# Reworking the last tile's split tail in the output phase: which PSUM banks and SBUF tiles its halves use

A Trainium2 kernel in raw Bass, reviewed for correctness before it was run.

## The reference

~~~python
import numpy as np
import jax
import jax.numpy as jnp
def _softmax(x, axis=-1):
    return jax.nn.softmax(x, axis=axis)
def _gelu(x):
    return jax.nn.gelu(x, approximate=True)
def _silu(x):
    return jax.nn.silu(x)
def _sigmoid(x):
    return jax.nn.sigmoid(x)
def _layernorm(x, axis=-1, eps=1e-05):
    m = jnp.mean(x, axis=axis, keepdims=True)
    v = jnp.var(x, axis=axis, keepdims=True)
    return (x - m) / jnp.sqrt(v + eps)
def _scatter_add(tgt, idx, src, axis=0):
    return tgt.at[idx].add(src)
def _segment_sum(src, seg, n):
    return jax.ops.segment_sum(src, seg, n)
kernel_name = 'mk_flamingo_gated_d1_seqx_r2_e78606'
def setup_inputs(seed: int=0):
    np.random.seed(seed)
    _w = jnp.asarray
    def _rec_inputs():
        import jax
        import jax.numpy as jnp
        _rk = jax.random.key(seed)
        x = -0.0005207 + 1.001 * jax.random.normal(jax.random.fold_in(_rk, 1), (2, 1024, 512), jnp.float32)
        _lenS = 1024 - jax.random.randint(jax.random.fold_in(_rk, 7), (2,), 0, max(1, 1024 // 4) + 1, jnp.int32)
        _lenS2 = 2048 - jax.random.randint(jax.random.fold_in(_rk, 8), (2,), 0, max(1, 2048 // 4) + 1, jnp.int32)
        _ctx_1024P = jax.random.normal(jax.random.fold_in(_rk, 11), (2, 16, 512), jnp.float32)
        _ctx_1024c = jax.random.dirichlet(jax.random.fold_in(_rk, 511), 0.3 * jnp.ones((16,), jnp.float32), (2, 2048))
        _ctx_1024t = jnp.einsum('bsk,bkd->bsd', _ctx_1024c, _ctx_1024P)
        _ctx_1024t = _ctx_1024t * jax.lax.rsqrt(jnp.mean(jnp.square(_ctx_1024t)) + 1e-12) * 0.953939
        ctx_1024 = -1.52775e-05 + 0.999936 * (_ctx_1024t + 0.3 * jax.random.normal(jax.random.fold_in(_rk, 611), (2, 2048, 512), jnp.float32))
        _g = jax.random.normal(jax.random.fold_in(_rk, 9001), (2, 1), jnp.float32)
        _g = jnp.sign(_g) * jnp.maximum(jnp.abs(_g), 1.0) + (_g == 0) * 1.0
        g_xattn = _g[0]
        g_ffn = _g[1]
        return (x, ctx_1024, g_xattn, g_ffn)
    x, ctx_1024, g_xattn, g_ffn = _rec_inputs()
    def _L0_xattn_setup():
        import jax, jax.numpy as jnp
        import numpy as np
        DIM = 512
        HEADS = 16
        DHEAD = 64
        INNER = HEADS * DHEAD
        EPS = 1e-05
        def layer_norm(x, g, b):
            mu = jnp.mean(x, axis=-1, keepdims=True)
            var = jnp.mean(jnp.square(x - mu), axis=-1, keepdims=True)
            return (x - mu) * jax.lax.rsqrt(var + EPS) * g + b
        def apply_rope(x, cos, sin):
            d2 = x.shape[-1] // 2
            x1, x2 = (x[..., :d2], x[..., d2:])
            return jnp.concatenate([x1 * cos - x2 * sin, x2 * cos + x1 * sin], axis=-1)
        key = jax.random.key(seed)
        ks = jax.random.split(key, 10)
        B, N, S = (8, 128, 2048)
        latents = jax.random.normal(ks[0], (B, N, DIM), dtype=jnp.float32)
        context = jax.random.normal(ks[1], (B, S, DIM), dtype=jnp.float32)
        cos = jax.random.uniform(ks[2], (S, DHEAD // 2), dtype=jnp.float32)
        sin = jax.random.uniform(ks[3], (S, DHEAD // 2), dtype=jnp.float32)
        init = lambda k, shp, fan_in: jax.random.normal(k, shp, dtype=jnp.float32) / np.sqrt(fan_in)
        return {'latents': latents, 'context': context, 'cos': cos, 'sin': sin, 'ln_lat_g': jnp.ones((DIM,), jnp.float32), 'ln_lat_b': jnp.zeros((DIM,), jnp.float32), 'ln_ctx_g': jnp.ones((DIM,), jnp.float32), 'ln_ctx_b': jnp.zeros((DIM,), jnp.float32), 'Wq': init(ks[4], (DIM, INNER), DIM), 'Wkv': init(ks[5], (DIM, 2 * INNER), DIM), 'Wo': init(ks[6], (INNER, DIM), INNER), 'bo': jnp.zeros((DIM,), jnp.float32)}
    _L0_xattn_all = _L0_xattn_setup()
    _L0_xattn_in = {k: v for k, v in _L0_xattn_all.items() if k in ('cos', 'sin', 'ln_lat_g', 'ln_lat_b', 'ln_ctx_g', 'ln_ctx_b', 'Wq', 'Wkv', 'Wo', 'bo')}
    del _L0_xattn_all
    def _L0_ffn_setup():
        import jax, jax.numpy as jnp
        import numpy as np
        INT8_MAX = 127.0
        def _absmax_scale(x, axes):
            amax = jnp.max(jnp.abs(x), axis=axes, keepdims=True)
            return jnp.maximum(amax, 1e-12) / INT8_MAX
        key = jax.random.key(seed)
        k1, k2 = jax.random.split(key)
        lhs = jax.random.normal(k1, (4, 4096, 512), dtype=jnp.float32)
        rhs = jax.random.normal(k2, (512, 512), dtype=jnp.float32)
        return {'lhs': lhs, 'rhs': rhs}
    _L0_ffn_all = _L0_ffn_setup()
    _L0_ffn_in = {k: v for k, v in _L0_ffn_all.items() if k in ('rhs',)}
    del _L0_ffn_all
    return {'x': x, 'ctx_1024': ctx_1024, 'g_xattn': g_xattn, 'g_ffn': g_ffn, 'L0_xattn_cos': _L0_xattn_in['cos'], 'L0_xattn_sin': _L0_xattn_in['sin'], 'L0_xattn_ln_lat_g': _L0_xattn_in['ln_lat_g'], 'L0_xattn_ln_lat_b': _L0_xattn_in['ln_lat_b'], 'L0_xattn_ln_ctx_g': _L0_xattn_in['ln_ctx_g'], 'L0_xattn_ln_ctx_b': _L0_xattn_in['ln_ctx_b'], 'L0_xattn_Wq': _L0_xattn_in['Wq'], 'L0_xattn_Wkv': _L0_xattn_in['Wkv'], 'L0_xattn_Wo': _L0_xattn_in['Wo'], 'L0_xattn_bo': _L0_xattn_in['bo'], 'L0_ffn_rhs': _L0_ffn_in['rhs']}
def reference(x, ctx_1024, g_xattn, g_ffn, L0_xattn_cos, L0_xattn_sin, L0_xattn_ln_lat_g, L0_xattn_ln_lat_b, L0_xattn_ln_ctx_g, L0_xattn_ln_ctx_b, L0_xattn_Wq, L0_xattn_Wkv, L0_xattn_Wo, L0_xattn_bo, L0_ffn_rhs):
    import jax
    import jax.numpy as jnp
    def _L0_xattn_ref(latents, context, cos, sin, ln_lat_g, ln_lat_b, ln_ctx_g, ln_ctx_b, Wq, Wkv, Wo, bo):
        import jax, jax.numpy as jnp
        import numpy as np
        DIM = 512
        HEADS = 16
        DHEAD = 64
        INNER = HEADS * DHEAD
        EPS = 1e-05
        def layer_norm(x, g, b):
            mu = jnp.mean(x, axis=-1, keepdims=True)
            var = jnp.mean(jnp.square(x - mu), axis=-1, keepdims=True)
            return (x - mu) * jax.lax.rsqrt(var + EPS) * g + b
        def apply_rope(x, cos, sin):
            d2 = x.shape[-1] // 2
            x1, x2 = (x[..., :d2], x[..., d2:])
            return jnp.concatenate([x1 * cos - x2 * sin, x2 * cos + x1 * sin], axis=-1)
        b, n, _ = latents.shape
        s = context.shape[1]
        lat = layer_norm(latents, ln_lat_g, ln_lat_b)
        ctx = layer_norm(context, ln_ctx_g, ln_ctx_b)
        q = (lat @ Wq).reshape(b, n, HEADS, DHEAD).transpose(0, 2, 1, 3)
        kv = ctx @ Wkv
        k, v = jnp.split(kv, 2, axis=-1)
        k = k.reshape(b, s, HEADS, DHEAD).transpose(0, 2, 1, 3)
        v = v.reshape(b, s, HEADS, DHEAD).transpose(0, 2, 1, 3)
        k = apply_rope(k, cos[None, None], sin[None, None])
        scale = DHEAD ** (-0.5)
        attn = jnp.einsum('bhnd,bhsd->bhns', q, k) * scale
        attn = jnp.clip(attn, -11.0, 11.0)
        attn = jax.nn.softmax(attn, axis=-1)
        out = jnp.einsum('bhns,bhsd->bhnd', attn, v)
        out = out.transpose(0, 2, 1, 3).reshape(b, n, INNER)
        return out @ Wo + bo
    def _L0_ffn_ref(lhs, rhs):
        import jax, jax.numpy as jnp
        import numpy as np
        INT8_MAX = 127.0
        def _absmax_scale(x, axes):
            amax = jnp.max(jnp.abs(x), axis=axes, keepdims=True)
            return jnp.maximum(amax, 1e-12) / INT8_MAX
        lhs_scale = _absmax_scale(lhs, (2,))
        rhs_scale = _absmax_scale(rhs, (0,))
        q_lhs = jnp.clip(jnp.round(lhs / lhs_scale), -INT8_MAX, INT8_MAX).astype(jnp.int8)
        q_rhs = jnp.clip(jnp.round(rhs / rhs_scale), -INT8_MAX, INT8_MAX).astype(jnp.int8)
        acc = jax.lax.dot_general(q_lhs, q_rhs, (((2,), (0,)), ((), ())), preferred_element_type=jnp.int32)
        return acc.astype(jnp.float32) * lhs_scale * rhs_scale
    x = x + jnp.tanh(g_xattn[0]) * _L0_xattn_ref(_layernorm(x, axis=-1), ctx_1024, L0_xattn_cos, L0_xattn_sin, L0_xattn_ln_lat_g, L0_xattn_ln_lat_b, L0_xattn_ln_ctx_g, L0_xattn_ln_ctx_b, L0_xattn_Wq, L0_xattn_Wkv, L0_xattn_Wo, L0_xattn_bo)
    x = x + jnp.tanh(g_ffn[0]) * _L0_ffn_ref(_layernorm(x, axis=-1), L0_ffn_rhs)
    return x
_drawn_inputs = setup_inputs
def setup_inputs(seed=0):
    import zlib
    import numpy as np
    out = dict(_drawn_inputs(seed))
    spreads = {'L0_xattn_ln_lat_g': (1.0, 0.6),
     'L0_xattn_ln_lat_b': (0.0, 0.544),
     'L0_xattn_ln_ctx_g': (1.0, 0.2),
     'L0_xattn_ln_ctx_b': (0.0, 0.1),
     'L0_xattn_bo': (0.0, 0.1)}
    factors = {'L0_xattn_cos': 6.205, 'L0_xattn_sin': 6.148}
    for name, (base, spread) in spreads.items():
        noise = np.random.default_rng([zlib.crc32(name.encode()), seed]).standard_normal(out[name].shape)
        drawn = base * np.exp(spread * noise) if base else spread * noise
        out[name] = jnp.asarray(drawn.astype(out[name].dtype))
    for name, factor in factors.items():
        out[name] = (out[name] * factor).astype(out[name].dtype)
    return out
~~~

## The kernel before

This version failed with a data race:

~~~text
PsumBankConflict: PSUM bank conflict (core 0): DVE READ(wo_ps) and the earlier PE WRITE(wo_ps) both use PSUM bank 1, partitions 0-31, and nothing orders them: the earlier instruction is PE instruction #6774 and engine DVE is only synchronized with PE instructions through #6766. Two engines may not access one 2048-byte PSUM bank within the same 32-partition quadrant at the same time, reads included and whether or not their bytes overlap (here partitions 0-127 on PE and 0-127 on DVE): the bank is one single-ported RAM per partition and the hardware does not arbitrate. On trn2 the NEFF runs to completion and NRT reports TRAINIUM_NC_ERROR_TYPE_PSUM_COLLISION (NRT_EXEC_COMPLETED_WITH_ERR, code 1004), a colliding read can return corrupted data and a colliding Activation or DVE write is mostly dropped; measured for every pairing of a PE write, an Activation read or write and a DVE read or write in one block, clean across quadrants and across banks. Order the two with a semaphore wait, or put them on different banks. (neuron-cc's scheduler fences such pairs, in a pass concourse does not run; Tile serializes the accesses to each PSUM bank.)
Prior Instruction I-7865 :  PE Matmult out=[dt.float32@wo_ps_set+768:[[1024, 128], [1, 256]]] in=[dt.float32r@wo_hi_set+3840:[[4096, 128], [1, 256]], dt.float32r@o_lo_set+1920:[[2048, 128], [1, 128]]] start_tensor_calc=False stop_tensor_calc=True tile_size=(128, 128) tile_position=(0, 0)  update:S[attended]++1
[cut]
~~~

Parts that the change does not touch are left out, as marked.

~~~python
from contextlib import ExitStack
import concourse.bass as bass
from concourse import mybir
F32 = mybir.dt.float32
F32R = mybir.dt.float32r
BF16 = mybir.dt.bfloat16
ALU = mybir.AluOpType
ACT = mybir.ActivationFunctionType
AX = mybir.AxisListType
P = 128
BATCH = 2
NQ = 1024
NS = 2048
DIM = 512
HEADS = 16
DHEAD = 64
HALF = DHEAD // 2
INNER = HEADS * DHEAD
KT = DIM // P
CH = 512
CT = CH // P
QCH = BATCH * NQ // CH
CCH = BATCH * NS // CH
QUADS = HEADS // 4
PAIRS = HEADS // 2
ALLPAIRS = BATCH * PAIRS
STEPS = NS // P
OT = INNER // P
SUM_ROWS = P // 4
EPS = 1e-5
SCALE = DHEAD**-0.5
CLIP_LOW = 1.670170079024566e-05
CLIP_HIGH = 59874.14171519782
INT8_MAX = 127.0
ROUND = 12582912.0
# ... lines 36 to 52 left out
):
    q_scr = nc.dram_tensor("q_scr", (BATCH, INNER, 2, NQ), F32, kind="Internal").ap()
    k_scr = nc.dram_tensor("k_scr", (BATCH, QUADS, 4, P, NS), F32, kind="Internal").ap()
    v_scr = nc.dram_tensor("v_scr", (BATCH * NS, INNER), F32, kind="Internal").ap()
    sum_scr = nc.dram_tensor("sum_scr", (ALLPAIRS, 2, 4, CH), F32, kind="Internal").ap()
    rec_scr = nc.dram_tensor("rec_scr", (ALLPAIRS, 2, 2, CH), F32, kind="Internal").ap()
    stat_scr = nc.dram_tensor("stat_scr", (2 * CCH, CH), F32, kind="Internal").ap()
    wo_scr = nc.dram_tensor("wo_scr", (2, INNER, DIM), F32, kind="Internal").ap()
    rhs_scr = nc.dram_tensor("rhs_scr", (DIM, DIM), BF16, kind="Internal").ap()
    scale_scr = nc.dram_tensor("scale_scr", (2, DIM), F32, kind="Internal").ap()
    o_scr = nc.dram_tensor("o_scr", (BATCH, INNER, NQ), F32, kind="Internal").ap()
# ... lines 64 to 146 left out
class PairEnds:
# ... lines 148 to 175 left out
    def reciprocals(self, dve, n, half):
# ... lines 177 to 179 left out
        dve.tensor_tensor(late.sum_both[:, half, :, :], late.sum_sq[:, half, 0:2, :], late.sum_sq[:, half, 2:4, :],
                          ALU.add).then_inc(late.sum_joined, 1)
        dve.wait_ge(late.sum_joined, turn + 1)
        if not isinstance(n, int) or n >= 1:
# ... lines 184 to 194 left out
def tools(nc, ctx):
    def sb(name, shape, dt=F32):
        return ctx.enter_context(nc.sbuf_tensor(name, shape, dt))
    def ps(name, shape, dt=F32):
        return ctx.enter_context(nc.psum_tensor(name, shape, dt))
    def sem(name):
        return ctx.enter_context(nc.semaphore(name))
# ... lines 202 to 211 left out
def projections(nc, ctx, x, context, context_t, stat_scr, cos_t, sin_t, affines, wq, wkv, wo, rhs_t, rhs, q_scr, k_scr, v_scr,
# ... lines 213 to 215 left out
    WST = 2
# ... lines 217 to 227 left out
    QSLOT = 4
    WQ_COLS = INNER // 2
# ... lines 230 to 253 left out
    RHS_ROWS = DIM // OT
# ... lines 255 to 279 left out
    CHUNK = (slice(0, CT), moments_made, meanvar_made, std_made, rstd_made, normed)
    SINGLE = [(slice(t, t + 1), front_moments_made, front_meanvar_made, front_std_made, front_rstd_made, front_normed)
              for t in range(CT)]
    WARM_EARLY = 56
    WARM_LATE = 10
# ... lines 285 to 322 left out
    MT = INNER // P
    IN_TURN = [(what, j) for j in range(QUADS) for what in "kv"]
    K_AHEAD = IN_TURN[:5] + [("k", 3), ("v", 2), ("v", 3)]
# ... lines 326 to 340 left out
    def _(sp):
# ... lines 342 to 390 left out
        def store_q(n, m):
# ... lines 392 to 394 left out
            for part, made, t in ((0, q_hi_made, q_hi), (1, q_lo_made, q_lo)):
                sp.wait_ge(made, g + 1)
                sp.dma_start(q_scr[b, m * P:(m + 1) * P, part, c0:c0 + CH],
                             t[:, s, :].bitcast(F32)).then_inc(q_stored[s], 16)
# ... lines 399 to 449 left out
        def store_k(c, quad, b, s0, part):
            s = quad % 2
            made, t = ((k_hi_made, k_hi), (k_lo_made, k_lo))[part]
            sp.wait_ge(made, QUADS * c + quad + 1)
            for half in range(2):
                sp.dma_start(k_scr[b, quad, 2 * part + half, :, bass.ds(s0, CH)],
                             t[:, s, half, :].bitcast(F32)).then_inc(k_stored[s], 16)
        def context_chunk(c, slot, ahead, order=IN_TURN, following=True):
            row, tok2 = sp.snap(2 * c + 2), sp.snap((c + 2) * CH)
            wo_row, rhs_row = [[sp.snap((c + i) * size) for i in (1, 2)] for size in (P, RHS_ROWS)]
# ... lines 460 to 493 left out
        sp.wait_ge(tok_lo_made, QCH + CCH)
        sp.wait_ge(ready.wo_stored, 32 * OT)
        load_pair(sp, 0, 0, 0, 0, 0)
        context_chunk(CCH - 1, 1, False, K_AHEAD, False)
# ... lines 498 to 502 left out
    def _(pool):
        pool.memset(ident[:, :], 0.0).then_inc(consts_set, 1)
        pool.memset(ident_bf[:, :], 0.0).then_inc(consts_set, 1)
        pool.memset(ones[:, :], 1.0).then_inc(consts_set, 1)
        pool.memset(eps_col[:, :], EPS).then_inc(consts_set, 1)
# ... lines 508 to 520 left out
    def _(act):
# ... lines 522 to 524 left out
        def split_weight(w):
            s = w % WST
            act.wait_ge(stage_in[s], 32 * (w // WST + 1))
            dst = wq_hi[:, w, :, :] if w < 2 else wkv_hi[:, w - 2, :]
            act.activation(dst, w_stage[:, s, :], ACT.Copy).then_inc(w_hi_made, 1)
        def sqrt(n, part=CHUNK):
            tiles, _, meanvar_made, std_made, _, _ = part
            twice = isinstance(n, int) and n < QCH
            act.wait_ge(meanvar_made, turns_before(n, part) + 1)
            act.activation(std[:, tiles], meanvar[:, tiles, 1], ACT.Sqrt, bias=(eps_sq if twice else eps_col)[:, 0:1],
                           scale=1.0 + EPS if twice else 1.0).then_inc(std_made, 1)
        def affine(n):
            which = 0 if isinstance(n, int) and n < QCH else 2
            if not isinstance(n, int) or n >= 1:
                act.wait_ge(tok_lo_made, n)
            for k in range(KT):
                act.wait_ge(turned, KT * n + k + 1)
                act.activation(tok[:, k, :], turn_ps[:, k, :], ACT.Identity, bias=gains[:, which + 1, k:k + 1],
                               scale=gains[:, which, k:k + 1]).then_inc(affine_made, 1)
        def sqrt_rows(c, slot):
            act.wait_ge(ctx_aggregated, c + 1)
            act.activation(std[:, :], stat[:, slot, 1, :], ACT.Sqrt, bias=eps_col[:, 0:1]).then_inc(ctx_std_made, 1)
        def affine_columns(c, slot):
            act.wait_ge(scaled, c + 1)
            for k in range(KT):
                act.activation(ctok[slot][:, k, :], ctok[slot][:, k, :], ACT.Identity, bias=gains[:, 3, k:k + 1],
                               scale=gains[:, 2, k:k + 1]).then_inc(affine_made, 1)
        def store_scales():
            act.wait_ge(rhs_inv_made, 1)
# ... lines 554 to 566 left out
        def wo_high(i):
            act.wait_ge(wo_in, 16 * (i + 1))
            if not (isinstance(i, int) and i == 0):
                act.wait_ge(ready.wo_stored, 32 * i)
            act.activation(wo_hi, wo_raw, ACT.Copy).then_inc(wo_hi_made, 1)
        for t in range(1, CT, 2):
            act.dma_start(raw[:, 0, t, :], x[t * P:(t + 1) * P, :]).then_inc(front_in[t], 16)
# ... lines 574 to 584 left out
        for n in range(QCH):
            for m in range(MT):
                g = MT * n + m
                act.wait_ge(q_summed, g + 1)
                if g >= QSLOT:
                    act.wait_ge(q_stored[g % QSLOT], 32 * (g // QSLOT))
                act.activation(q_hi[:, g % QSLOT, :], proj_ps[:, g % 4, :], ACT.Copy).then_inc(q_hi_made, 1)
                if (n, m) == (0, 0):
                    sqrt(1)
# ... lines 594 to 613 left out
        def context_chunk(c, slot, ahead, order=IN_TURN):
            if ahead:
                sqrt_rows(c + 1, 1 - slot)
            for what, j in order:
                if what == "k":
# ... lines 619 to 623 left out
                    if not (isinstance(c, int) and c == 0 and j < 2):
                        act.wait_ge(k_turning, QUADS * c + j - 1)
                    act.activation(k_raw[:, j % 2, :, :], banks(what, j, order), ACT.Copy).then_inc(k_copied, 1)
                    if j == 0 and ahead:
                        wo_high(c + 1)
# ... lines 629 to 632 left out
                if not (isinstance(c, int) and c == 0):
                    act.wait_ge(v_stored[j], 16 * c)
                act.activation(v_out[:, j, :], banks(what, j, order), ACT.Copy).then_inc(v_copied, 1)
        context_chunk(0, 0, True)
        with act.Fori(0, CCH // 2 - 1) as i:
# ... lines 638 to 644 left out
    def _(dve):
        def measure(n, slot, part=CHUNK):
# ... lines 647 to 656 left out
            for t in range(CT)[tiles]:
                last = dve.bn_aggr(meanvar[:, t, :], moments[:, t, :])
            last.then_inc(meanvar_made, 1)
        def normalise(n, slot, part=CHUNK):
            tiles, _, _, std_made, rstd_made, normed = part
            dve.wait_ge(std_made, turns_before(n, part) + 1)
            dve.reciprocal(rstd[:, tiles], std[:, tiles]).then_inc(rstd_made, 1)
            dve.wait_ge(rstd_made, turns_before(n, part) + 1)
            for t in range(CT)[tiles]:
# ... lines 666 to 683 left out
        def normalise_columns(c, slot):
# ... lines 685 to 688 left out
            dve.wait_ge(centred, c + 1)
            dve.tensor_tensor(ctok[slot], ctok[slot], spread[1], ALU.mult).then_inc(scaled, 1)
        def rhs_column(i):
            dve.wait_ge(rhs_col_in, 16 * (i + 1))
            dve.tensor_reduce(rhs_amax[:, i:i + 1], rhs_col[:, :], AX.X, ALU.max,
                              apply_absolute_value=True).then_inc(rhs_amax_made, 1)
        def rhs_scale():
            dve.wait_ge(rhs_amax_made, KT)
            dve.tensor_scalar(rhs_scales[:, 0, :], rhs_amax[:, :], 1e-12, 1.0 / INT8_MAX, ALU.max,
                              ALU.mult).then_inc(rhs_scale_made, 1)
            dve.wait_ge(rhs_scale_made, 1)
            dve.reciprocal(rhs_scales[:, 1, :], rhs_scales[:, 0, :]).then_inc(rhs_inv_made, 1)
# ... lines 701 to 768 left out
        def context_chunk(c, slot, ahead):
# ... lines 770 to 772 left out
            for j in range(QUADS):
# ... lines 774 to 783 left out
                dve.tensor_tensor(k_rot[:, s, 0, :], k_cos[:, 0, :], k_sin[:, 1, :], ALU.subtract).then_inc(k_rotated, 1)
                dve.tensor_tensor(k_rot[:, s, 1, :], k_cos[:, 1, :], k_sin[:, 0, :], ALU.add).then_inc(k_rotated, 1)
                dve.wait_ge(k_rotated, 2 * g + 2)
                if not (isinstance(c, int) and c == 0 and j < 2):
# ... lines 788 to 878 left out
def attention(nc, ctx, load_pair, k_st, q_st, v_st, kqv_in, v_stored, late, ends, gate_tanh, bo, ready,
              bo_row, o_scr, ones):
    sb, ps, sem = tools(nc, ctx)
    BATCH_UNITS = 4
    UNITS = 2 * STEPS
    BATCHES = UNITS // BATCH_UNITS
    HALF_BATCHES = BATCHES // 2
    BANKS = 3
    ADDS = 2 * HALF_BATCHES - 1
# ... lines 888 to 902 left out
    KQV = 16 * 10
    TERMS = ((0, 0), (1, 0), (0, 1))
# ... lines 905 to 916 left out
    def _(sp):
# ... lines 918 to 936 left out
        def load_prepared():
            sp.wait_ge(ready.wo_stored, 32 * OT)
            sp.wait_ge(ready.rhs_stored, 16 * OT)
            sp.wait_ge(ready.scale_stored, 16)
            sp.dma_start(bo_row[:, :], bo.broadcast_to((P, DIM))).then_inc(bo_in, 16)
# ... lines 942 to 969 left out
    def _(pe):
        def scores(n, slot, b):
            if b == 0:
                pe.wait_ge(kqv_in[slot], KQV * (n // 2 + 1))
            for u in range(b * BATCH_UNITS, (b + 1) * BATCH_UNITS):
# ... lines 975 to 980 left out
                for t, (k_part, q_part) in enumerate(TERMS):
                    for a in range(2):
                        rows = slice(a * DHEAD, (a + 1) * DHEAD)
                        last = pe.matmul(score_ps[:, u % BANKS, a, :], k_st[slot][rows, k_part, s * P:(s + 1) * P],
                                         q_st[slot][rows, q_part, cols], start=(t == 0), stop=(t == len(TERMS) - 1))
                last.then_inc(scored, 1)
        def values(n, slot, b):
# ... lines 988 to 997 left out
        def sums(n, half):
# ... lines 999 to 1001 left out
            for j in range(2):
                for a in range(2):
                    row = (2 * j + a) * SUM_ROWS
                    last = pe.matmul(sum_ps[row:row + SUM_ROWS, :], ones[:, 0:SUM_ROWS], prob_sum[:, half, j, a, :],
                                     start=True, stop=True)
            last.then_inc(summed, 1)
        def pair(n, slot):
# ... lines 1009 to 1022 left out
    def _(act):
        def exps(n, b):
            for u in range(b * BATCH_UNITS, (b + 1) * BATCH_UNITS):
# ... lines 1026 to 1028 left out
                act.wait_ge(scored, UNITS * n + u + 1)
                act.activation(prob[:, b % 2, u % BATCH_UNITS, :], score_ps[:, u % BANKS, :, :], ACT.Exp, scale=SCALE
                               ).then_inc(exped, 1)
        def copy_values(n, half):
            act.wait_ge(valued, BATCHES * n + HALF_BATCHES * (half + 1))
            if not first(n):
                act.wait_ge(late.o_made, 2 * n + half - 1)
            act.activation(late.o_raw[:, half * CH:(half + 1) * CH], value_ps[:, :], ACT.Copy).then_inc(late.o_copied, 1)
        def copy_sums(n, half):
            act.wait_ge(summed, 2 * n + half + 1)
            if not (first(n) and half == 0):
                act.wait_ge(late.sum_stored, 16 * (2 * n + half))
            act.activation(late.sum_row[:, :], sum_ps[:, :], ACT.Copy).then_inc(late.sum_copied, 1)
        def pair(n, slot):
            for b in range(BATCHES):
# ... lines 1044 to 1052 left out
                if isinstance(n, int) and n == ALLPAIRS - 2 and b == 6:
                    act.wait_ge(bo_in, 16)
                    act.activation(late.bo_gated[:, :], bo_row[:, :], ACT.Copy, scale=gate_tanh[:, 0:1])
        all_pairs(act, pair)
        act.wait_ge(late.o_loaded[0], 16)
        act.activation(late.o_hi[:, 0, :, :], late.o_in[:, 0, :, :], ACT.Copy).then_inc(late.o_hi_made, 1)
        copy_values(ALLPAIRS - 1, 1)
        copy_sums(ALLPAIRS - 1, 1)
    @block.vector
    def _(dve):
        def clip(n, b):
            tile = prob[:, b % 2, :, :]
            dve.wait_ge(exped, UNITS * n + (b + 1) * BATCH_UNITS)
            dve.tensor_scalar(tile, tile, CLIP_LOW, CLIP_HIGH, ALU.max, ALU.min).then_inc(clipped, 1)
        def add_probs(n, b):
            half, part = divmod(b, HALF_BATCHES)
# ... lines 1069 to 1072 left out
            if part == 0:
                if not first(n):
                    dve.wait_ge(summed, 2 * (n - 1) + half + 1)
                dve.tensor_tensor(total, halves[0], halves[1], ALU.add).then_inc(added, 1)
                return
            for j in range(2):
                dve.wait_ge(added, before + j)
                dve.tensor_tensor(total, total, halves[j], ALU.add).then_inc(added, 1)
        def pair(n, slot):
            for b in range(BATCHES):
# ... lines 1083 to 1093 left out
def output(nc, ctx, x, o_scr, out, late, ends, gate_tanh, ident_bf, eps_col):
    sb, ps, sem = tools(nc, ctx)
    TILES = BATCH * NQ // P
    TPB = NQ // P
    DEPTH = 5
    PEELED = TPB
    LAST = ALLPAIRS - 1
    o_lo = sb("o_lo", [P, 2, OT, P], F32R)
    x_in = sb("x_in", [P, 2, DIM])
    x_bias = sb("x_bias", [P, 2, DIM])
    x_mid = sb("x_mid", [P, 4, DIM])
    y_clip = sb("y_clip", [P, DIM])
    unround = sb("unround", [P, 1])
    y_int = sb("y_int", [P, 2, DIM], BF16)
    y_qt = sb("y_qt", [P, 2, KT, P], BF16)
    moments = sb("moments3", [P, 6])
    spacer = sb("spacer3", [P, 1])
    warm = sb("warm3", [P, 1])
    meanvar = sb("meanvar3", [P, 2, 2])
    std = sb("std3", [P, 2, 1])
    rstd = sb("rstd3", [P, 1])
    amax = sb("amax", [P, 1])
    lscale = sb("lscale", [P, 1])
    linv = sb("linv", [P, 1])
    lgate = sb("lgate", [P, 4, 1])
    z = sb("z", [P, 2, DIM])
    res = sb("res", [P, 2, DIM])
    last_res = sb("last_res", [P, DIM])
    wo_ps = ps("wo_ps", [P, 2, DIM])
    turn_ps = ps("turn3_ps", [P, 2, 2 * KT, P], BF16)
    ffn_ps = ps("ffn_ps", [P, 2, DIM])
    y = ps("y", [P, DIM])
    y_round = ps("y_round", [P, DIM])
    x_loaded = [sem(f"x_loaded{i}") for i in range(2)]
    o_lo_made = sem("o_lo_made3")
    biased = sem("biased")
    attended = sem("attended")
    mid_made = sem("mid_made")
    chain = sem("chain")
    CHAIN = 8
    meanvar_made = sem("meanvar_made3")
    std_made = sem("std_made3")
    unround_set = sem("unround_set")
    int_made = sem("int_made")
    int_turned = sem("int_turned")
    qt_copied = sem("qt_copied")
    multiplied = sem("multiplied")
    z_made = sem("z_made")
    res_made = sem("res_made")
    res_stored = [sem(f"res_stored{i}") for i in range(2)]
    END = TILES - 1
    ES = END % 2
    HALVES = [slice(h * DIM // 2, (h + 1) * DIM // 2) for h in range(2)]
    KHALVES = [range(h * KT // 2, (h + 1) * KT // 2) for h in range(2)]
    end_moments = sb("end_moments", [P, 2, 6])
    round_col = sb("round_col", [P, 1])
    end_attended = sem("end_attended")
    end_mid_made = sem("end_mid_made")
    end_rounded = sem("end_rounded")
    end_clipped = sem("end_clipped")
    end_low_made = sem("end_low_made")
    end_high_made = sem("end_high_made")
    end_turned = sem("end_turned")
    end_copied = sem("end_copied")
    end_multiplied = sem("end_multiplied")
    end_z_made = sem("end_z_made")
    end_res_made = sem("end_res_made")
    end_stored = sem("end_stored")
    def first(t, k=1):
        return isinstance(t, int) and t < k
    def is_last(t):
        return isinstance(t, int) and t == TILES - 1
    def there(t):
        return not isinstance(t, int) or 0 <= t < TILES
    def all_turns(eng, turn):
        for t in range(PEELED):
# ... lines 1170 to 1175 left out
    def mid_slot(eng, t):
        return t % 4 if isinstance(t, int) else eng.snap(t % 4)
    block = ctx.enter_context(nc.Block())
    @block.sync
    def _(sp):
        def load_x(t, s, row):
            if not first(t, 2):
                sp.wait_ge(biased, t - 1)
            sp.dma_start(x_in[:, s, :], x[bass.ds(row, P), :]).then_inc(x_loaded[s], 16)
        def turn(t, slots):
# ... lines 1186 to 1198 left out
            if isinstance(t, int) and t in (4, 5):
                for half in range(2):
                    (ends.store_reciprocals if t == 4 else ends.load_reciprocals)(sp, LAST, half)
            if isinstance(t, int) and t == TPB - 1:
                for half in range(2):
# ... lines 1204 to 1207 left out
        for tile in (END - 2, END - 1):
            sp.wait_ge(res_made, tile + 1)
            sp.dma_start(out[tile * P:(tile + 1) * P, :], res[:, tile % 2, :]).then_inc(res_stored[tile % 2], 16)
        sp.wait_ge(end_res_made, 1)
        sp.dma_start(out[END * P:(END + 1) * P, HALVES[0]], last_res[:, HALVES[0]]).then_inc(end_stored, 16)
        for s in range(2):
            sp.wait_ge(res_stored[s], 16 * (TILES // 2 - s))
        sp.wait_ge(end_stored, 32)
    @block.tensor
    def _(pe):
        def turn(t, slots):
            terms = []
            if there(t - 1):
                s = slots[1]
                pe.wait_ge(late.o_hi_made, t)
                if not first(t - 1, 2):
                    pe.wait_ge(mid_made, t - 2)
                terms = [(o[:, s, k, :], w[:, k, :]) for o, w in
                         ((late.o_hi, late.wo_hi), (late.o_hi, late.wo_lo), (o_lo, late.wo_hi)) for k in range(OT)]
            def attend(part):
                for n in part:
                    last = pe.matmul(wo_ps[:, slots[1], :], *terms[n], start=(n == 0), stop=(n == 3 * OT - 1))
                return last
            def attend_half(part, half):
                for n in part:
                    o, w = terms[n]
                    last = pe.matmul(wo_ps[:, ES, HALVES[half]], o, w[:, HALVES[half]], start=False,
                                     stop=(half == 1 and n == 3 * OT - 1))
                return last
            if first(t - 1) and terms:
                pe.wait_ge(late.prepared_in, 64)
            if terms:
                attend(range(0, 2 * OT))
            if is_last(t - 3):
                for half in range(2):
                    pe.wait_ge((end_low_made, end_high_made)[half], 1)
                    for k in KHALVES[half]:
                        last = pe.transpose(turn_ps[:, ES, k, :], y_int[:, ES, k * P:(k + 1) * P], ident_bf[:, :])
                    last.then_inc(end_turned, 1)
                pe.wait_ge(z_made, t - 4)
                for half in range(2):
                    for k in range(KT):
                        if half == 0 and k % (KT // 2) == 0:
                            pe.wait_ge(end_copied, 1 + k // (KT // 2))
                        last = pe.matmul(ffn_ps[:, ES, HALVES[half]], y_qt[:, ES, k, :], late.rhs_qt[:, k, HALVES[half]],
                                         start=(k == 0), stop=(k == KT - 1))
                    last.then_inc(end_multiplied, 1)
                return
            if there(t - 3):
                s = slots[3]
                pe.wait_ge(int_made, t - 2)
                if not first(t - 3, 2):
                    pe.wait_ge(qt_copied, t - 4)
                for k in range(KT):
                    last = pe.transpose(turn_ps[:, s, k, :], y_int[:, s, k * P:(k + 1) * P], ident_bf[:, :])
                last.then_inc(int_turned, 1)
            if terms:
                pe.wait_ge(o_lo_made, t)
                if is_last(t - 1):
                    attend_half(range(2 * OT, 3 * OT), 0).then_inc(end_attended, 1)
                    attend_half(range(2 * OT, 3 * OT), 1).then_inc(attended, 1)
                else:
                    attend(range(2 * OT, 3 * OT)).then_inc(attended, 1)
            if there(t - 3):
                pe.wait_ge(qt_copied, t - 2)
                if not first(t - 3, 2):
                    pe.wait_ge(z_made, t - 4)
                for k in range(KT):
                    last = pe.matmul(ffn_ps[:, s, :], y_qt[:, s, k, :], late.rhs_qt[:, k, :],
                                     start=(k == 0), stop=(k == KT - 1))
                last.then_inc(multiplied, 1)
        all_turns(pe, turn)
    @block.scalar
    def _(act):
        def turn(t, slots):
            if there(t) and not first(t):
                s = slots[0]
                act.wait_ge(late.o_loaded[s], 16 * (t // 2 + 1))
                if not first(t, 2):
                    act.wait_ge(attended, t - 1)
                act.activation(late.o_hi[:, s, :, :], late.o_in[:, s, :, :], ACT.Copy).then_inc(late.o_hi_made, 1)
            if there(t - 2):
                s = slots[2]
                act.wait_ge(meanvar_made, t - 1)
                act.activation(std[:, s, :], meanvar[:, s, 1:2], ACT.Sqrt, bias=eps_col[:, 0:1]).then_inc(std_made, 1)
            if is_last(t - 3):
                act.wait_ge(multiplied, t - 4)
                for half in range(2):
                    act.wait_ge(end_turned, half + 1)
                    part = slice(KHALVES[half].start, KHALVES[half].stop)
                    act.activation(y_qt[:, ES, part, :], turn_ps[:, ES, part, :], ACT.Copy).then_inc(end_copied, 1)
            elif there(t - 3):
                s = slots[3]
                act.wait_ge(int_turned, t - 2)
                if not first(t - 3, 2):
                    act.wait_ge(multiplied, t - 4)
                act.activation(y_qt[:, s, :, :], turn_ps[:, s, 0:KT, :], ACT.Copy).then_inc(qt_copied, 1)
            if is_last(t - 2):
                act.wait_ge(chain, CHAIN * (t - 2) + 6)
                act.activation(y_round[:, HALVES[1]], y[:, HALVES[1]], ACT.Identity, scale=linv[:, 0:1],
                               bias=round_col[:, 0:1]).then_inc(end_rounded, 1)
                act.wait_ge(chain, CHAIN * (t - 1))
                act.wait_ge(int_turned, t - 3)
                act.activation(y_int[:, ES, HALVES[0]], y_clip[:, HALVES[0]], ACT.Identity, bias=unround[:, 0:1]
                               ).then_inc(end_low_made, 1)
            elif there(t - 2):
                s = slots[2]
                act.wait_ge(chain, CHAIN * (t - 1))
                if not first(t - 2, 2):
                    act.wait_ge(int_turned, t - 3)
                act.activation(y_int[:, s, :], y_clip[:, :], ACT.Identity, bias=unround[:, 0:1]).then_inc(int_made, 1)
            if there(t - 5) and not (isinstance(t, int) and t - 5 >= END - 2):
                s = slots[5]
                row = act.snap((t - 5) * P)
                act.wait_ge(res_made, t - 4)
                act.dma_start(out[bass.ds(row, P), :], res[:, s, :]).then_inc(res_stored[s], 16)
            if is_last(t - 5):
                act.wait_ge(end_res_made, 2)
                act.dma_start(out[END * P:(END + 1) * P, HALVES[1]], last_res[:, HALVES[1]]).then_inc(end_stored, 16)
        act.wait_ge(unround_set, 2)
        act.activation(warm[:, :], eps_col[:, :], ACT.Sqrt)
        all_turns(act, turn)
    @block.vector
    def _(dve):
        def measure(t, slots):
            s, s4 = slots[2], mid_slot(dve, t - 2)
            if is_last(t - 2):
                dve.wait_ge(biased, t - 1)
                dve.wait_ge(res_made, t - 5)
                for half, (done, made, count) in enumerate(((end_attended, end_mid_made, 1), (attended, mid_made, t - 1))):
                    cols = HALVES[half]
                    dve.wait_ge(done, count)
                    dve.scalar_tensor_tensor(out=x_mid[:, s4, cols], in0=wo_ps[:, s, cols], scalar=gate_tanh[:, 0:1],
                                             in1=x_bias[:, s, cols], op0=ALU.mult, op1=ALU.add).then_inc(made, 1)
                    dve.wait_ge(made, count)
                    last = dve.bn_stats(end_moments[:, half, :], x_mid[:, s4, cols])
                last.then_inc(chain, 1)
                dve.wait_ge(chain, CHAIN * (t - 2) + 1)
                dve.memset(spacer[:, :], 0.0)
                dve.bn_aggr(meanvar[:, s, :], end_moments[:, :, :].rearrange("p h m -> p (h m)")
                            ).then_inc(meanvar_made, 1)
                return
            dve.wait_ge(attended, t - 1)
            dve.wait_ge(biased, t - 1)
            if not first(t - 2, 4):
                dve.wait_ge(res_made, t - 5)
            dve.scalar_tensor_tensor(out=x_mid[:, s4, :], in0=wo_ps[:, s, :], scalar=gate_tanh[:, 0:1],
                                     in1=x_bias[:, s, :], op0=ALU.mult, op1=ALU.add).then_inc(mid_made, 1)
            dve.wait_ge(late.o_loaded[0], 16)
            dve.wait_ge(mid_made, t - 1)
            dve.bn_stats(moments[:, :], x_mid[:, s4, :]).then_inc(chain, 1)
            dve.wait_ge(chain, CHAIN * (t - 2) + 1)
            dve.memset(spacer[:, :], 0.0)
            dve.bn_aggr(meanvar[:, s, :], moments[:, :]).then_inc(meanvar_made, 1)
        def finish(t, slots):
            s, s4 = slots[4], mid_slot(dve, t - 4)
            if is_last(t - 4):
                dve.wait_ge(res_made, t - 5)
                for half, cols in enumerate(HALVES):
                    dve.wait_ge(end_multiplied, half + 1)
                    dve.scalar_tensor_tensor(out=z[:, s, cols], in0=ffn_ps[:, s, cols], scalar=lgate[:, s4, :],
                                             in1=late.scale_row[:, cols], op0=ALU.mult, op1=ALU.mult
                                             ).then_inc(end_z_made, 1)
                    dve.wait_ge(end_z_made, half + 1)
                    dve.tensor_tensor(last_res[:, cols], z[:, s, cols], x_mid[:, s4, cols], ALU.add
                                      ).then_inc(end_res_made, 1)
                return
            dve.wait_ge(multiplied, t - 3)
            if not first(t - 4, 2):
                dve.wait_ge(res_made, t - 5)
            dve.scalar_tensor_tensor(out=z[:, s, :], in0=ffn_ps[:, s, :], scalar=lgate[:, s4, :],
                                     in1=late.scale_row[:, :], op0=ALU.mult, op1=ALU.mult).then_inc(z_made, 1)
        def quantise(t, slots):
            s, s4 = slots[2], mid_slot(dve, t - 2)
            base = CHAIN * (t - 2)
            dve.wait_ge(std_made, t - 1)
            dve.reciprocal(rstd[:, :], std[:, s, :]).then_inc(chain, 1)
            dve.wait_ge(chain, base + 2)
            dve.tensor_scalar(y[:, :], x_mid[:, s4, :], meanvar[:, s, 0:1], rstd[:, 0:1],
                              ALU.subtract, ALU.mult).then_inc(chain, 1)
            dve.wait_ge(chain, base + 3)
            dve.tensor_reduce(amax[:, :], y[:, :], AX.X, ALU.max, apply_absolute_value=True).then_inc(chain, 1)
            dve.wait_ge(chain, base + 4)
            dve.tensor_scalar(lscale[:, :], amax[:, :], 1e-12, 1.0 / INT8_MAX, ALU.max, ALU.mult).then_inc(chain, 1)
            dve.wait_ge(chain, base + 5)
            if is_last(t - 2):
                dve.reciprocal(linv[:, :], lscale[:, :]).then_inc(chain, 1)
                dve.wait_ge(chain, base + 6)
                dve.tensor_scalar(y_round[:, HALVES[0]], y[:, HALVES[0]], linv[:, 0:1], ROUND, ALU.mult, ALU.add
                                  ).then_inc(chain, 1)
                dve.wait_ge(int_made, t - 2)
                for half, (done, count, made) in enumerate(((chain, base + 7, chain), (end_rounded, 1, end_clipped))):
                    dve.wait_ge(done, count)
                    dve.tensor_scalar(y_clip[:, HALVES[half]], y_round[:, HALVES[half]], ROUND + INT8_MAX,
                                      ROUND - INT8_MAX, ALU.min, ALU.max).then_inc(made, 1)
                dve.wait_ge(end_clipped, 1)
                dve.wait_ge(int_turned, t - 3)
                dve.tensor_scalar(y_int[:, ES, HALVES[1]], y_clip[:, HALVES[1]], ROUND, None, ALU.subtract
                                  ).then_inc(end_high_made, 1)
                dve.tensor_scalar(lgate[:, s4, :], lscale[:, :], gate_tanh[:, 1:2], None, ALU.mult)
                return
            dve.tensor_scalar(lgate[:, s4, :], lscale[:, :], gate_tanh[:, 1:2], None, ALU.mult)
            dve.reciprocal(linv[:, :], lscale[:, :]).then_inc(chain, 1)
            dve.wait_ge(chain, base + 6)
            dve.tensor_scalar(y_round[:, :], y[:, :], linv[:, 0:1], ROUND, ALU.mult, ALU.add).then_inc(chain, 1)
            dve.wait_ge(chain, base + 7)
            if not first(t - 2):
                dve.wait_ge(int_made, t - 2)
            dve.tensor_scalar(y_clip[:, :], y_round[:, :], ROUND + INT8_MAX, ROUND - INT8_MAX,
                              ALU.min, ALU.max).then_inc(chain, 1)
        def turn(t, slots):
            if there(t - 2):
# ... lines 1420 to 1429 left out
    def _(pool):
        def turn(t, slots):
# ... lines 1432 to 1436 left out
            if there(t - 1):
                s = slots[1]
                pool.wait_ge(x_loaded[s], 16 * ((t - 1) // 2 + 1))
                if not first(t - 1, 2):
                    pool.wait_ge(mid_made, t - 2)
                pool.tensor_tensor(x_bias[:, s, :], x_in[:, s, :], late.bo_gated[:, :], ALU.add).then_inc(biased, 1)
            if there(t - 4) and not is_last(t - 4):
                s, s4 = slots[4], mid_slot(pool, t - 4)
                pool.wait_ge(z_made, t - 3)
                if not first(t - 4, 2):
                    pool.wait_ge(res_stored[s], 16 * ((t - 4) // 2))
                pool.tensor_tensor(res[:, s, :], z[:, s, :], x_mid[:, s4, :], ALU.add).then_inc(res_made, 1)
            if isinstance(t, int) and t == 5:
                for half in range(2):
                    ends.normalise(pool, LAST, half)
        pool.memset(unround[:, :], -ROUND).then_inc(unround_set, 1)
        pool.memset(round_col[:, :], ROUND).then_inc(unround_set, 1)
        all_turns(pool, turn)
def kernel(x, ctx_1024, g_xattn, g_ffn, L0_xattn_cos, L0_xattn_sin, L0_xattn_ln_lat_g, L0_xattn_ln_lat_b,
# ... lines 1456 to 1480 left out
    arrays = {name: np.ascontiguousarray(a) for name, a in arrays.items()}
    nc = bacc.Bacc("TRN2", target_bir_lowering=False, num_devices=1)
    args = [nc.dram_tensor(name, a.shape, mybir.dt.from_np(a.dtype), kind="ExternalInput").ap()
            for name, a in arrays.items()]
    result = nc.dram_tensor("out_dram", (BATCH * NQ, DIM), F32, kind="ExternalOutput").ap()
    flamingo_kernel(nc, *args, result)
    ran = run_bass_kernel_spmd(nc, [arrays], core_ids=[0])
    return ran.results[0]["out_dram"].reshape(BATCH, NQ, DIM)
~~~

## The change

The output phase shortens the latency of its final tile by processing it in column halves on several engines at once. This version keeps that split but ensures that two engines never work in one PSUM bank together. The last attention projection goes back to the ordinary whole-tile path. The second half of the transpose and of the FFN product moves to the other slot's bank, behind waits for that slot's previous tile. The last tile's normalised and rounded values go to new SBUF tiles, `y_end` and `round_end`, so ScalarE and VectorE can each take half of them.

~~~diff
--- before.py
+++ after.py
@@ -1144,12 +1144,12 @@
     END = TILES - 1
     ES = END % 2
     HALVES = [slice(h * DIM // 2, (h + 1) * DIM // 2) for h in range(2)]
     KHALVES = [range(h * KT // 2, (h + 1) * KT // 2) for h in range(2)]
-    end_moments = sb("end_moments", [P, 2, 6])
+    OTHER = 1 - ES
+    y_end = sb("y_end", [P, DIM])
+    round_end = sb("round_end", [P, DIM])
     round_col = sb("round_col", [P, 1])
-    end_attended = sem("end_attended")
-    end_mid_made = sem("end_mid_made")
     end_rounded = sem("end_rounded")
     end_clipped = sem("end_clipped")
     end_low_made = sem("end_low_made")
     end_high_made = sem("end_high_made")
@@ -1227,30 +1227,25 @@
             def attend(part):
                 for n in part:
                     last = pe.matmul(wo_ps[:, slots[1], :], *terms[n], start=(n == 0), stop=(n == 3 * OT - 1))
                 return last
-            def attend_half(part, half):
-                for n in part:
-                    o, w = terms[n]
-                    last = pe.matmul(wo_ps[:, ES, HALVES[half]], o, w[:, HALVES[half]], start=False,
-                                     stop=(half == 1 and n == 3 * OT - 1))
-                return last
             if first(t - 1) and terms:
                 pe.wait_ge(late.prepared_in, 64)
             if terms:
                 attend(range(0, 2 * OT))
             if is_last(t - 3):
                 for half in range(2):
                     pe.wait_ge((end_low_made, end_high_made)[half], 1)
+                    pe.wait_ge(qt_copied, t - 4 + half)
                     for k in KHALVES[half]:
-                        last = pe.transpose(turn_ps[:, ES, k, :], y_int[:, ES, k * P:(k + 1) * P], ident_bf[:, :])
+                        last = pe.transpose(turn_ps[:, (ES, OTHER)[half], k, :], y_int[:, ES, k * P:(k + 1) * P], ident_bf[:, :])
                     last.then_inc(end_turned, 1)
-                pe.wait_ge(z_made, t - 4)
                 for half in range(2):
+                    pe.wait_ge(z_made, t - 4 + half)
                     for k in range(KT):
                         if half == 0 and k % (KT // 2) == 0:
                             pe.wait_ge(end_copied, 1 + k // (KT // 2))
-                        last = pe.matmul(ffn_ps[:, ES, HALVES[half]], y_qt[:, ES, k, :], late.rhs_qt[:, k, HALVES[half]],
+                        last = pe.matmul(ffn_ps[:, (ES, OTHER)[half], HALVES[half]], y_qt[:, ES, k, :], late.rhs_qt[:, k, HALVES[half]],
                                          start=(k == 0), stop=(k == KT - 1))
                     last.then_inc(end_multiplied, 1)
                 return
             if there(t - 3):
@@ -1262,13 +1257,9 @@
                     last = pe.transpose(turn_ps[:, s, k, :], y_int[:, s, k * P:(k + 1) * P], ident_bf[:, :])
                 last.then_inc(int_turned, 1)
             if terms:
                 pe.wait_ge(o_lo_made, t)
-                if is_last(t - 1):
-                    attend_half(range(2 * OT, 3 * OT), 0).then_inc(end_attended, 1)
-                    attend_half(range(2 * OT, 3 * OT), 1).then_inc(attended, 1)
-                else:
-                    attend(range(2 * OT, 3 * OT)).then_inc(attended, 1)
+                attend(range(2 * OT, 3 * OT)).then_inc(attended, 1)
             if there(t - 3):
                 pe.wait_ge(qt_copied, t - 2)
                 if not first(t - 3, 2):
                     pe.wait_ge(z_made, t - 4)
@@ -1294,18 +1285,18 @@
                 act.wait_ge(multiplied, t - 4)
                 for half in range(2):
                     act.wait_ge(end_turned, half + 1)
                     part = slice(KHALVES[half].start, KHALVES[half].stop)
-                    act.activation(y_qt[:, ES, part, :], turn_ps[:, ES, part, :], ACT.Copy).then_inc(end_copied, 1)
+                    act.activation(y_qt[:, ES, part, :], turn_ps[:, (ES, OTHER)[half], part, :], ACT.Copy).then_inc(end_copied, 1)
             elif there(t - 3):
                 s = slots[3]
                 act.wait_ge(int_turned, t - 2)
                 if not first(t - 3, 2):
                     act.wait_ge(multiplied, t - 4)
                 act.activation(y_qt[:, s, :, :], turn_ps[:, s, 0:KT, :], ACT.Copy).then_inc(qt_copied, 1)
             if is_last(t - 2):
                 act.wait_ge(chain, CHAIN * (t - 2) + 6)
-                act.activation(y_round[:, HALVES[1]], y[:, HALVES[1]], ACT.Identity, scale=linv[:, 0:1],
+                act.activation(round_end[:, HALVES[1]], y_end[:, HALVES[1]], ACT.Identity, scale=linv[:, 0:1],
                                bias=round_col[:, 0:1]).then_inc(end_rounded, 1)
                 act.wait_ge(chain, CHAIN * (t - 1))
                 act.wait_ge(int_turned, t - 3)
                 act.activation(y_int[:, ES, HALVES[0]], y_clip[:, HALVES[0]], ACT.Identity, bias=unround[:, 0:1]
@@ -1330,24 +1321,8 @@
     @block.vector
     def _(dve):
         def measure(t, slots):
             s, s4 = slots[2], mid_slot(dve, t - 2)
-            if is_last(t - 2):
-                dve.wait_ge(biased, t - 1)
-                dve.wait_ge(res_made, t - 5)
-                for half, (done, made, count) in enumerate(((end_attended, end_mid_made, 1), (attended, mid_made, t - 1))):
-                    cols = HALVES[half]
-                    dve.wait_ge(done, count)
-                    dve.scalar_tensor_tensor(out=x_mid[:, s4, cols], in0=wo_ps[:, s, cols], scalar=gate_tanh[:, 0:1],
-                                             in1=x_bias[:, s, cols], op0=ALU.mult, op1=ALU.add).then_inc(made, 1)
-                    dve.wait_ge(made, count)
-                    last = dve.bn_stats(end_moments[:, half, :], x_mid[:, s4, cols])
-                last.then_inc(chain, 1)
-                dve.wait_ge(chain, CHAIN * (t - 2) + 1)
-                dve.memset(spacer[:, :], 0.0)
-                dve.bn_aggr(meanvar[:, s, :], end_moments[:, :, :].rearrange("p h m -> p (h m)")
-                            ).then_inc(meanvar_made, 1)
-                return
             dve.wait_ge(attended, t - 1)
             dve.wait_ge(biased, t - 1)
             if not first(t - 2, 4):
                 dve.wait_ge(res_made, t - 5)
@@ -1364,9 +1339,9 @@
             if is_last(t - 4):
                 dve.wait_ge(res_made, t - 5)
                 for half, cols in enumerate(HALVES):
                     dve.wait_ge(end_multiplied, half + 1)
-                    dve.scalar_tensor_tensor(out=z[:, s, cols], in0=ffn_ps[:, s, cols], scalar=lgate[:, s4, :],
+                    dve.scalar_tensor_tensor(out=z[:, s, cols], in0=ffn_ps[:, (ES, OTHER)[half], cols], scalar=lgate[:, s4, :],
                                              in1=late.scale_row[:, cols], op0=ALU.mult, op1=ALU.mult
                                              ).then_inc(end_z_made, 1)
                     dve.wait_ge(end_z_made, half + 1)
                     dve.tensor_tensor(last_res[:, cols], z[:, s, cols], x_mid[:, s4, cols], ALU.add
@@ -1382,24 +1357,25 @@
             base = CHAIN * (t - 2)
             dve.wait_ge(std_made, t - 1)
             dve.reciprocal(rstd[:, :], std[:, s, :]).then_inc(chain, 1)
             dve.wait_ge(chain, base + 2)
-            dve.tensor_scalar(y[:, :], x_mid[:, s4, :], meanvar[:, s, 0:1], rstd[:, 0:1],
+            y_tile = y_end if is_last(t - 2) else y
+            dve.tensor_scalar(y_tile[:, :], x_mid[:, s4, :], meanvar[:, s, 0:1], rstd[:, 0:1],
                               ALU.subtract, ALU.mult).then_inc(chain, 1)
             dve.wait_ge(chain, base + 3)
-            dve.tensor_reduce(amax[:, :], y[:, :], AX.X, ALU.max, apply_absolute_value=True).then_inc(chain, 1)
+            dve.tensor_reduce(amax[:, :], y_tile[:, :], AX.X, ALU.max, apply_absolute_value=True).then_inc(chain, 1)
             dve.wait_ge(chain, base + 4)
             dve.tensor_scalar(lscale[:, :], amax[:, :], 1e-12, 1.0 / INT8_MAX, ALU.max, ALU.mult).then_inc(chain, 1)
             dve.wait_ge(chain, base + 5)
             if is_last(t - 2):
                 dve.reciprocal(linv[:, :], lscale[:, :]).then_inc(chain, 1)
                 dve.wait_ge(chain, base + 6)
-                dve.tensor_scalar(y_round[:, HALVES[0]], y[:, HALVES[0]], linv[:, 0:1], ROUND, ALU.mult, ALU.add
+                dve.tensor_scalar(round_end[:, HALVES[0]], y_end[:, HALVES[0]], linv[:, 0:1], ROUND, ALU.mult, ALU.add
                                   ).then_inc(chain, 1)
                 dve.wait_ge(int_made, t - 2)
                 for half, (done, count, made) in enumerate(((chain, base + 7, chain), (end_rounded, 1, end_clipped))):
                     dve.wait_ge(done, count)
-                    dve.tensor_scalar(y_clip[:, HALVES[half]], y_round[:, HALVES[half]], ROUND + INT8_MAX,
+                    dve.tensor_scalar(y_clip[:, HALVES[half]], round_end[:, HALVES[half]], ROUND + INT8_MAX,
                                       ROUND - INT8_MAX, ALU.min, ALU.max).then_inc(made, 1)
                 dve.wait_ge(end_clipped, 1)
                 dve.wait_ge(int_turned, t - 3)
                 dve.tensor_scalar(y_int[:, ES, HALVES[1]], y_clip[:, HALVES[1]], ROUND, None, ALU.subtract
~~~

## The check

The check is the build for the chip, then a run in the instruction-level simulator with its race detector on. The run must end, and the outputs must be finite and agree with the reference within bounds. The ways it can end:

A. it passes
B. a data race: two accesses to the same memory (SBUF, PSUM or DRAM) that nothing orders, a PSUM bank conflict among them
C. a semaphore race: a wait that different increments can meet, or an increment or clear that is not ordered with a wait and can change what the wait sees
D. deadlock or hang: instructions wait on each other for ever, whether the build finds the cycle, the simulator stops, or the run times out
E. NaN or inf turns up in an output or on the way
F. wrong values: finite, but they differ from the reference by more than the check allows
G. a read of memory that was never written or still holds another tile's data, or an access out of bounds
H. the build refuses the kernel: no space, an operand or instruction that the hardware rules do not allow, or a check of the builder such as low-precision accumulation
I. the chip stops the program with an error

## The review, before the run

Constants: `TILES` = 16, `END` = 15, `ES` = 1, `OTHER` = 0. Tile 15 is attended on turn 16, measured and quantised on 17, transposed and multiplied on 18, finished on 19 and stored on 20. The earlier failure was inside turn 16's half-wise code, so those tail turns are Python integers.

**PSUM banks, the main risk.** `wo_ps`, `turn_ps` and `ffn_ps` have 2048-byte slots, one bank each. With `y` and `y_round` that is 8 banks.

- `wo_ps` slot 1: PE writes tile 15 after `mid_made` >= 14, which means tile 13 was read. There is now one `attended` increment, the 16th, after all 24 matmuls. DVE waits `attended` >= 16. The reported conflict is closed.
- `turn_ps`: half 0 goes to slot 1 behind `qt_copied` >= 14 (tile 13 copied). Half 1 goes to slot 0 behind `qt_copied` >= 15 (tile 14 copied on ACT turn 17). ACT reads slot 1 after `end_turned` 1 while PE writes slot 0, and slot 0 after `end_turned` 2. PE never returns to either slot.
- `ffn_ps`: half 0 goes to slot 1 with `z_made` >= 14, half 1 to slot 0 with `z_made` >= 15. Tiles 0 to 14 give exactly 15 increments. DVE reads slot 1 after `end_multiplied` 1 while PE works in slot 0.
- `y` and `y_round`: only DVE touches them now, because the last tile uses SBUF.

**Indices.** Transposes k = 2, 3 write `turn_ps[:, 0, 2:4]`, and ACT copies the same block into `y_qt[:, 1, 2:4]`. FFN half 1 writes columns 256:512 of slot 0, and `finish` reads `ffn_ps[:, (ES, OTHER)[half], cols]`. These match. Each FFN group starts at k = 0 in its own bank, so neither clears the other's written-bits.

**Counts.** For tile 15 base = 120. `bn_stats` makes 121, then rstd, y, amax, lscale and linv reach 126. The first round half makes 127 and the first clip half 128. ACT waits 126 and 128. `mid_made` and `meanvar_made` still rise once per tile. The removed semaphores have no remaining visible use.

**Deadlock.** `z_made` 15 comes from DVE turn 18, which needs `multiplied` 15 from PE turn 17. That needs `qt_copied` 15 from ACT turn 17, which needs `int_turned` 15 and so `int_made` 15 from ACT turn 16. `end_rounded` is made on ACT after linv, before DVE's second clip. There is no cycle.

**SBUF.** `y_end` is written whole before chain 123, and ACT reads it at 126. The engines write disjoint halves of `round_end`, and DVE reads ACT's half after `end_rounded`. `y_clip` is reused after `int_made` 15, `y_int` slot 1 after `int_turned` 14, `y_qt` slot 1 after `multiplied` 14, and `z` slot 1 after `res_made` 14. `x_mid` slot 3 is reused after `res_made` 12. Space grows by about 4 KiB per partition. Attention uses all eight PSUM banks as well, so its allocations must be released before this phase.

**Stores.** `res_stored` ends at 128 and 112 and `end_stored` at 32, as SP expects.

**Numerics.** The arithmetic is unchanged apart from ordinary whole-tile statistics. ACT's fused multiply-add can only flip a rare rounding tie.

**Least trust.** `lgate` for tile 15 is written by the final instruction of `quantise`, with no increment. `finish` reads it on turn 19 as a per-partition scalar. The waits before half 0 are `res_made` 14 and `end_multiplied` 1. They trace back on DVE only to `end_high_made`, one instruction earlier. No semaphore therefore proves the write complete.

What separates the two is in-order DVE execution with at least tile 14's 512-column z operation between. The Trainium skill's VectorE page reports that one intervening DVE operation removes this stale read. A detector that insists on a semaphore for every same-engine dependency would object. The pattern predates this change, but the earlier run stopped before reaching it.

Chances: A 81%, B 11%, C 1%, D 2%, E 0.5%, F 2%, G 1%, H 1%, I 0.5%.

Forecast: A.

## The result

The version failed with a data race.

~~~text
RaceCondition: Single-core race (core 0)
READ(lgate) without proper synchronization with prior op WRITE(lgate) which is DVE instruction #1112, but this READ is only synchronized with DVE instructions through #1111.
Prior Instruction I-8451 : DVE TensorScalarPtr out=[dt.float32@lgate_set+3:[[4, 128], [1, 1]]] in=[dt.float32@lscale_set:[[1, 128], [1, 1]], dt.float32@gate_tanh_set+1:[[2, 128], [1, 1]]] op0=AluOpType.mult reverse0=False op1=AluOpType.bypass reverse1=False apply_transpose=False is_tensor_scalar_addr=False is_scalar_tensor_tensor=False is_tensor_tensor_scan=False negate_second_output=False 
Current Instruction I-8457 : DVE TensorScalarPtr wait:S[end_multiplied]>=1 out=[dt.float32@z_set+512:[[1024, 128], [1, 256]]] in=[dt.float32@ffn_ps_set+512:[[1024, 128], [1, 256]], dt.float32@lgate_set+3:[[4, 128], [1, 1]], dt.float32@scale_row_set:[[512, 128], [1, 256]]] op0=AluOpType.mult reverse0=False op1=AluOpType.mult reverse1=False apply_transpose=False is_tensor_scalar_addr=False is_scalar_tensor_tensor=True is_tensor_tensor_scan=False negate_second_output=False  update:S[end_z_made]++1
~~~

## The repair

A later version passed the same check. Against the failing version:

~~~diff
--- before.py
+++ after.py
@@ -1370,23 +1370,23 @@
                 dve.reciprocal(linv[:, :], lscale[:, :]).then_inc(chain, 1)
                 dve.wait_ge(chain, base + 6)
                 dve.tensor_scalar(round_end[:, HALVES[0]], y_end[:, HALVES[0]], linv[:, 0:1], ROUND, ALU.mult, ALU.add
                                   ).then_inc(chain, 1)
                 dve.wait_ge(int_made, t - 2)
                 for half, (done, count, made) in enumerate(((chain, base + 7, chain), (end_rounded, 1, end_clipped))):
                     dve.wait_ge(done, count)
                     dve.tensor_scalar(y_clip[:, HALVES[half]], round_end[:, HALVES[half]], ROUND + INT8_MAX,
                                       ROUND - INT8_MAX, ALU.min, ALU.max).then_inc(made, 1)
+                dve.tensor_scalar(lgate[:, s4, :], lscale[:, :], gate_tanh[:, 1:2], None, ALU.mult)
                 dve.wait_ge(end_clipped, 1)
                 dve.wait_ge(int_turned, t - 3)
                 dve.tensor_scalar(y_int[:, ES, HALVES[1]], y_clip[:, HALVES[1]], ROUND, None, ALU.subtract
                                   ).then_inc(end_high_made, 1)
-                dve.tensor_scalar(lgate[:, s4, :], lscale[:, :], gate_tanh[:, 1:2], None, ALU.mult)
                 return
             dve.tensor_scalar(lgate[:, s4, :], lscale[:, :], gate_tanh[:, 1:2], None, ALU.mult)
             dve.reciprocal(linv[:, :], lscale[:, :]).then_inc(chain, 1)
             dve.wait_ge(chain, base + 6)
             dve.tensor_scalar(y_round[:, :], y[:, :], linv[:, 0:1], ROUND, ALU.mult, ALU.add).then_inc(chain, 1)
             dve.wait_ge(chain, base + 7)
             if not first(t - 2):
                 dve.wait_ge(int_made, t - 2)
             dve.tensor_scalar(y_clip[:, :], y_round[:, :], ROUND + INT8_MAX, ROUND - INT8_MAX,
~~~

## Which parts matter

Each of these was run through the same check:

- only the part of the repair at lines 1379 to 1379 (from `dve.wait_ge(end_clipped, 1)`) of the failing version: failed with a data race ("RaceCondition: Single-core race (core 0) / WRITE(lgate) without proper synchronization with prior op WRITE(lgate) which is DVE instruction #1111, but this WRITE is only synchronized with DVE instructions through #1110. / Prior Instruction I-8448 : DVE TensorScalarPtr out=[dt.float32@lgate_set+3:[[4, 128], [1, 1]]] in=[dt.float32@lscale_set:[[1, 128], [1, 1]], dt.float32@gate_tanh_set+1:[[2, 128], [1, 1]]] op0=AluOpType.mult reverse0=False op1=AluOpType.bypass reverse1=False apply_transpose=False is_tensor_scalar_addr=False is_scalar_tensor_tensor=False i")
- only the part of the repair at lines 1383 to 1383 (from `dve.tensor_scalar(lgate[:, s4, :], lscale[:, :], gate_tanh[:, 1:2], No`) of the failing version: gave wrong values ("output 0 (2, 1024, 512): relative error 3.703e-02 (under 2e-2 is asked for); farthest at (1, 920, 231): -100.89479064941406 for -65.463623046875")

## Why

**The fault.** In the `is_last(t - 2)` branch of `quantise`, the last statement before `return` is

`dve.tensor_scalar(lgate[:, s4, :], lscale[:, :], gate_tanh[:, 1:2], None, ALU.mult)`

It has no `then_inc`. It stands after the `y_int` write that carries `.then_inc(end_high_made, 1)`. The reader is `finish`, which takes `scalar=lgate[:, s4, :]` after `dve.wait_ge(end_multiplied, half + 1)`.

`t - 2` = 15 puts the write on turn 17, and `t - 4` = 15 puts the read on turn 19. Slot 15 % 4 = 3 is the `lgate_set+3` of the message. A wait on `end_multiplied` together with `z_set+512` and 256 columns fits only half 0 of this branch.

**What the read's wait proves.** `end_multiplied` 1 comes from PE's first FFN half. That half waits for `end_copied` 2, which ACT gives after `end_turned` 2. PE gives `end_turned` 2 after waiting for `end_high_made`. So the chain ends at the `y_int` write.

In code order the second clip, the `y_int` write and the `lgate` write follow one another. The message calls the `lgate` write #1112 and says the read is synchronised only through #1111, so #1111 is the `y_int` write. The other wait in `finish`, `res_made` at 14, reaches no further by the detector's account.

PE does wait for `z_made` 15 before its second FFN half. That comes after `end_multiplied` 1, so it cannot help half 0.

**Why it appeared now.** The diff does not touch the `lgate` write. In the reading statement it changes only `in0`; the `lgate` operand and the wait before it stay as they were. The version before stopped at a conflict on `wo_ps`. This run got past that and reached the final `finish`.

The ordinary path lacks the fault: there the `lgate` write stands before the `linv` reciprocal, which increments `chain`. Later waits on that tile's results therefore cover it.

**The repair.** It moves the same statement to before `dve.wait_ge(end_clipped, 1)`, so ahead of the `y_int` write. The increment of `end_high_made` now belongs to a later instruction on the same in-order engine. The chain that ends in `end_multiplied` 1 therefore covers the `lgate` write as well. `lscale` is already complete there, because `dve.wait_ge(chain, base + 5)` precedes it.

This adds real order between the write and the read and hides nothing from the detector. It relies on a later DVE completion standing for an earlier one, which the detector accepts.

**The parts.** Both halves of the move are needed.

- With only the added line, `lgate` is written twice. The first write is #1111, and the second is synchronised only through #1110, the clip that raises `end_clipped`. The detector reports write against write, although the `y_int` operation lies between them.
- With only the deletion, tile 15 never gets its gate. Slot 3 then keeps the value of tile 11, since 11 % 4 = 3. The worst element, (1, 920, 231), is row 1024 + 920 = 1944, inside tile 15's rows 1920 to 2047. That agrees.

**Not settled.** An increment on the `lgate` write with a wait in `finish` should also serve (not run). Whether the earlier version would have met the same race after its bank conflict was not run.

## On a chip

Probably only the checker objects: the Trainium skill's VectorE page measured a stale per-partition scalar when the reader is the very next VectorE operation with no semaphore, and found that one operation between removes it; here, by the code, tile 14's `z` operation lies between, and the read also waits for a round trip through PE and ACT that starts at the `y_int` write, one instruction before the `lgate` write. No run on a chip is shown.

## The review in hindsight

The review found the exact place and chose another letter. Its sentence "They trace back on DVE only to `end_high_made`, one instruction earlier" says in substance what the tool's message says, and "No semaphore therefore proves the write complete" is the verdict.

The step that went wrong was to rest the forecast on the next one, true in itself: "What separates the two is in-order DVE execution with at least tile 14's 512-column z operation between." That answers what a chip would do, while the check is a race detector. The review noted that "A detector that insists on a semaphore for every same-engine dependency would object", yet gave B only 11%. The forecast leaned, without support, on the detector accepting distance on one engine as order.

The code pointed the other way. Dependent DVE steps in `quantise` wait on DVE's own `chain` at `base + 2` to `base + 7`, and `finish` waits on `end_z_made` straight after producing it. The ordinary path also puts its `lgate` write ahead of an increment of `chain`; comparing the two branches would have shown the last-tile write to be the odd one out.

"The pattern predates this change, but the earlier run stopped before reaching it" was a reason for more suspicion, since no run shown had tested that line. The checks of `wo_ps` held: its conflict did not return.

## What to carry to other kernels

When a special last-trip branch is split out of a loop body, check that each compute write in it still stands at or before a compute instruction of the same engine whose increment the reader's wait can be traced to. A write after the last increment that the reader's wait can be traced to is not covered by that wait, even when reader and writer share an engine and other operations lie between; the race detector reported both a read and a second write of that kind. After a run that stopped early, treat unchanged code behind the stop as untested. When moving such a write, add the new place and delete the old one together: either alone failed here.
